# A change to a kernel

A Trainium2 kernel in raw Bass for eight cores. Each change is traced through the code before it is run; then its result is given, and at the end why.

## The inputs

From the reference program:

~~~python
kernel_name = 'mk_seq_preln_d1_jaxref_1024_4da2b6'
~~~

The reference program's inputs, by name, type and shape, before any split over the cores:

~~~text
L0_attn_hidden_states: float32 [8, 2048, 1024]
L0_attn_Wq: float32 [1024, 1024]
L0_attn_bq: float32 [1024]
L0_attn_Wk: float32 [1024, 1024]
L0_attn_bk: float32 [1024]
L0_attn_Wv: float32 [1024, 1024]
L0_attn_bv: float32 [1024]
L0_attn_Wo: float32 [1024, 1024]
L0_attn_bo: float32 [1024]
L0_ffn_wqkv: float32 [2, 1024, 1536]
L0_ffn_q_scale: float32 [2, 64]
L0_ffn_k_scale: float32 [2, 64]
L0_ffn_wo: float32 [2, 512, 1024]
L0_ffn_ln_g: float32 [2, 1024]
L0_ffn_ln_b: float32 [2, 1024]
L0_ffn_w1: float32 [2, 1024, 5460]
L0_ffn_b1: float32 [2, 5460]
L0_ffn_w2: float32 [2, 2730, 1024]
L0_ffn_b2: float32 [2, 1024]
~~~

## The kernel

This version passes the check below. Parts that the changes do not touch are left out, as marked.

~~~python
import contextlib
import numpy as np
import ml_dtypes
import concourse.bass as bass
import concourse.mybir as mybir
from concourse.bass_utils import run_bass_kernel_spmd
F32 = mybir.dt.float32
BF16 = mybir.dt.bfloat16
AF = mybir.ActivationFunctionType
ALU = mybir.AluOpType
AX = mybir.AxisListType
BF = ml_dtypes.bfloat16
N = 2048
DM = 1024
NT = 16
# ... lines 16 to 42 left out
def _inner_xpos_tables():
# ... lines 44 to 50 left out
    scale = base[None, :] ** power[:, None]
    scale = np.concatenate([scale, scale], -1)
    return (np.cos(freqs) * scale, np.sin(freqs) * scale,
            np.cos(freqs) / scale, np.sin(freqs) / scale)
# ... lines 55 to 65 left out
def host_constants():
# ... lines 67 to 76 left out
    c["mats"] = np.concatenate([np.eye(128), _two_heads(R_O.T), _two_heads(_rot_half_mat().T),
                                _two_heads(np.ones((64, 64))), np.full((128, 128), 1.0 / DM)],
# ... lines 79 to 134 left out
    def up(self, *key, by=1):
        self.count += by
        self.table[key] = self.count
        return self.handle, by
    def at(self, *key):
        return self.handle, self.table[key] if self.known else 1
# ... lines 141 to 149 left out
FIRST_UNIT = (0, 3, 8, 13)
LAST_UNIT = (2, 7, 12, 17)
def build_program(values, known):
# ... lines 153 to 172 left out
    stack = contextlib.ExitStack()
    def SB(name, shape, dt, where=stack):
        return where.enter_context(nc.sbuf_tensor(name, shape, dt)).ap()
    def PSUM(name, shape, dt):
        return stack.enter_context(nc.psum_tensor(name, shape, dt)).ap()
    def sem(name):
        return Sem(stack.enter_context(nc.semaphore(name)), values.setdefault(name, {}), known)
    def ring(name, n):
        return [sem(f"{name}{i}") for i in range(n)]
    with stack:
        SC = [PSUM("SC0", [128, 1024], F32), PSUM("SC1", [128, 1024], F32)]
        CX = PSUM("CX", [128, 1024], F32)
        FL = PSUM("FL", [128, 1024], F32)
        BANK = [t[:, h * 512:(h + 1) * 512] for t in (SC[0], SC[1], CX, FL) for h in range(2)]
        mats = SB("mats", [128, 640], BF16); matsf = SB("matsf", [128, 256], F32)
        idb, R_OT, R_IT, hsum, mean = [mats[:, i * 128:(i + 1) * 128] for i in range(5)]
        idf, swap = matsf[:, 0:128], matsf[:, 128:256]
        par = SB("params", [128, 160], F32)
        bq_sb, bk_sb = par[:, 0:8], par[:, 8:16]
        layers = lambda a, n: par[:, a:a + 2 * n].rearrange("p (l n) -> p l n", l=2)
# ... lines 193 to 198 stand in the diff
        nmean = SB("nmean", [128, 2], F32); nmr = SB("nmr", [128, 2], F32); lnv = SB("lnv", [128, 2], F32); rstd = SB("rstd", [128, 2], F32)
        qmax = SB("qmax", [128, 8], F32); qk2 = SB("qk2", [128, 2], F32)
        pmax = SB("pmax", [128, 4], F32); negB = SB("negB", [128, 2], F32)
        smax = SB("smax", [128, 4], F32); negBi = SB("negBi", [128, 2], F32)
        outer = contextlib.ExitStack()
        va = SB("va", [128, NT, 8, 3, 64], BF16, outer)
        qT = [SB(f"qT{i}", [128, N], BF16, outer) for i in range(2)]
        kT = [SB(f"kT{i}", [128, N], BF16, outer) for i in range(2)]
        SB("pad0", [128, 64], BF16, outer)
        hT = SB("hT", [128, DC, N], BF16, outer)
        SB("pad1", [128, 32], BF16, outer)
        cosO = SB("cosO", [128, N], BF16, outer); sinO = SB("sinO", [128, N], BF16, outer)
        qraw = [SB(f"qraw{i}", [128, 512], BF16, outer) for i in range(2)]
        sq = [SB(f"sq{i}", [128, 512], BF16, outer) for i in range(2)]
        t1 = [SB(f"t1_{i}", [128, 512], F32, outer) for i in range(2)]
        fourth = contextlib.ExitStack()
        xt3 = SB("xt3", [128, 1024], F32, fourth)
        fourth.close()
        t2 = [SB(f"t2_{i}", [128, 512], F32, outer) for i in range(2)]
        b_rep = SB("b_rep", [128, 1024], F32, outer)
        first = contextlib.ExitStack()
        wqk0 = SB("wqk0", [128, 2, 1024], BF16, first)
        first.close()
        E = [SB(f"E{i}", [128, 1024], BF16, outer) for i in range(4)]
# ... lines 223 to 228 stand in the diff
        SB("pad2", [128, 1024], BF16, outer)
        qks = SB("qks", [128, 256], F32, outer); qka = SB("qka", [128, 256], F32, outer)
        tiles = contextlib.ExitStack()
        xt = [SB(f"xt{i}", [128, 1024], F32, tiles) for i in range(3)]
        tiles.close()
        wqk = [SB(f"wqk{i + 1}", [128, 2, 1024], BF16, outer) for i in range(3)]
        outer.close()
        inner = contextlib.ExitStack()
        xfT = SB("xfT", [128, DC, 2052], F32, inner)
        xb = SB("xb", [128, DC, 2052], BF16, inner)
        tab = contextlib.ExitStack()
        cq8 = SB("cq8", [128, N], BF16, tab); sq8 = SB("sq8", [128, N], BF16, tab)
        ckb = SB("ckb", [128, N], BF16, tab); skb = SB("skb", [128, N], BF16, tab)
        tab.close()
# ... lines 243 to 245 left out
        att = contextlib.ExitStack()
        CAi = SB("CAi", [128, 512], F32, att); CBi = SB("CBi", [128, 512], F32, att)
        rdi = SB("rdi", [128, 512], F32, att)
        qri = [SB(f"qri{i}", [128, 512], BF16, att) for i in range(2)]
        wvi_st = contextlib.ExitStack()
        wvi = SB("wvi", [128, DC, 512], BF16, wvi_st)
        wvi_st.close()
        Ei = [SB(f"Ei{i}", [128, 2, 512], BF16, att) for i in range(4)]
        att.close()
        fin = contextlib.ExitStack()
        xr = [SB(f"xr{i}", [128, 1024], F32, fin) for i in range(4)]
        fin.close()
        hn = SB("hn", [128, DC, 1024], BF16, inner)
        vst = contextlib.ExitStack()
        last = contextlib.ExitStack()
# ... lines 261 to 264 left out
        last.close()
        vi = SB("vi", [128, 4, NT, 3, 64], BF16, vst)
        cxi = SB("cxi", [128, 4, N], BF16, vst)
        more = contextlib.ExitStack()
        w1 += [SB(f"w1_{i}", [128, 1024], BF16, more) for i in (5, 6)]
        more.close()
        qi1 = SB("qi1", [128, N], BF16, vst)
        wst = contextlib.ExitStack()
        qi0 = SB("qi0", [128, N], BF16, wst); ki0 = SB("ki0", [128, N], BF16, wst)
        wst.close()
        woi = SB("woi", [128, 4, 1024], BF16, vst)
        more = contextlib.ExitStack()
        w1 += [SB("w1_7", [128, 1024], BF16, more)]
        more.close()
# ... lines 279 to 281 left out
        vst.close()
# ... lines 283 to 286 left out
        rot_st = contextlib.ExitStack()
# ... lines 288 to 291 left out
        rot_st.close()
# ... lines 293 to 295 left out
        inner.close()
# ... lines 297 to 300 left out
        cst = sem("const_loaded"); idl = sem("idb_loaded"); ini = sem("memset_done"); vones = sem("va_ones")
        x_ld = ring("x_loaded", 8)
        bst = sem("row_stats"); rlv = sem("row_lnvar"); rrs = sem("row_rstd"); h_rdy = sem("h_ready")
        h_tp = sem("h_transposed"); hT_ev = sem("hT_evicted")
        wv_ld = ring("wv_loaded", 8); v_mm = sem("v_mm"); v_ev = sem("v_evicted")
        bvr = sem("bv_loaded")
# ... lines 307 to 310 left out
        def sp_ln1(e):
# ... lines 312 to 319 left out
            e.dma_start(b_rep, dw["bv_rep"]).then_inc(*bvr.up("bv", by=16))
# ... lines 321 to 327 left out
            e.dma_start(matsf, dconst["matsf"]).then_inc(*cst.up("matsf", by=16))
            e.dma_start(qks, dw["qks_rep"]).then_inc(*cst.up("all", by=16))
            for t in range(8, NT):
                sp_x_tile(e, t)
        V_ORDER = ([(t, 0) for t in range(4)] + [(t, 1) for t in range(4)]
                   + [(t, h) for t in range(4, NT) for h in range(2)])
        V_STEP = {th: n for n, th in enumerate(V_ORDER)}
        def dve_row_stats(e, ph, t, src):
            if t >= 2:
                e.wait_ge(*h_rdy.at(t - 2) if ph == 0 else h0_rdy.at(t - 2))
            for i in range(2):
                e.bn_stats(bns[:, t % 2, i * 6:(i + 1) * 6],
# ... lines 340 to 357 stand in the diff
            for t in range(NT + 5):
                if t < NT:
                    e.wait_ge(*x_ld[t % 8].at(t))
                    dve_row_stats(e, 0, t, XS[t % 8])
                s, r = divmod(t - 6, 4)
                for j in (2 * s, 2 * s + 1):
                    if r == 0 and 0 <= s < 4:
                        dve_qk_raw(e, 0, j)
                    elif r == 1 and 0 <= s < 4:
                        dve_qk_sin(e, 0, j)
                    elif r == 2 and 0 <= s < 4:
                        dve_qk_max(e, 0, j)
                if 5 <= t < NT + 5:
                    if t == 5:
                        e.wait_ge(*bvr.at("bv"))
                    dve_v_evict(e, 2 * t - 10)
                    dve_v_evict(e, 2 * t - 9)
            dve_bound(e, 0)
        def dve_v_evict(e, n):
            t, h = V_ORDER[n]
            e.wait_ge(*v_mm.at(n))
            pairs = lambda a: a.rearrange("p (a d) -> p a d", a=8)
            e.tensor_tensor(va[:, t, :, 2 * h, :], pairs(BANK[n % 4]), pairs(b_rep[:, h * 512:(h + 1) * 512]),
                            ALU.add).then_inc(*v_ev.up(n))
        def act_ln1(e):
            e.wait_ge(*ini.at("ln125"))
            e.activation(lnv[:, 0:1], eps5, AF.Ln).then_inc(*rlv.up("tables"))
# ... lines 385 to 397 stand in the diff
                                 scale=rstd[:, i:i + 1]).then_inc(*h_rdy.up(t))
                if t >= 1:
                    e.wait_ge(*h_tp.at(t - 1))
                    e.copy(hT[:, :, (t - 1) * 128:t * 128],
                           TP1[(t - 1) % 2].rearrange("p (c n) -> p c n", c=DC)).then_inc(*hT_ev.up(t - 1))
            act_bound(e, 0)
        TP1 = [BANK[4].bitcast(BF16), BANK[5].bitcast(BF16)]
        def pool_ln1(e):
            for h in range(2):
                for c in range(0, DC, 2):
                    e.dma_start(wvo[:, c:c + 2, h * 512:(h + 1) * 512],
                                dw["wv_r"][c:c + 2, :, h * 512:(h + 1) * 512].rearrange("c p n -> p c n")
# ... lines 410 to 421 left out
            vones.up("ones", by=0)
            for c in range(DC):
                if c == 0:
                    e.wait_ge(*v_mm.at(2 * NT - 1))
# ... lines 426 to 437 left out
        def pe_ln1(e):
            e.wait_ge(*idl.at("idb"))
            for t in range(NT + 4):
# ... lines 441 to 444 left out
                if t < NT:
# ... lines 446 to 452 left out
                if 3 <= t < NT + 3:
# ... lines 454 to 463 left out
        qk_mm = sem("qk_mm"); qk_raw = sem("qk_raw"); qk_rot = sem("qk_rot"); qk_sin = sem("qk_sin")
        qk_sq = sem("qk_squared"); qk_nrm = sem("qk_norm"); qk_max = sem("qk_max"); qk_out = sem("qk_out")
        bd_q = sem("bound_qk"); bd_p = sem("bound_prod"); bd_sw = sem("bound_swap")
        bd_m = sem("bound_max"); bd_l = sem("bound_ln"); bd_e = sem("bound_exp"); bd_n = sem("bound_neg")
        wo_ld = sem("wo_loaded")
# ... lines 469 to 493 left out
        def dve_qk_raw(e, g, j):
# ... lines 495 to 499 left out
            e.tensor_scalar(qraw[i], FLB[i], b, None, ALU.add, ALU.bypass).then_inc(*qk_raw.up(g, j, 0))
# ... lines 501 to 504 left out
            e.scalar_tensor_tensor(t1[i], FLB[i], b, cosO[:, s * 512:(s + 1) * 512], ALU.add,
                                   ALU.mult).then_inc(*qk_raw.up(g, j, 1))
# ... lines 507 to 509 left out
        def dve_qk_sin(e, g, j):
            s, i = divmod(j, 2)
            e.wait_ge(*qk_rot.at(g, j))
            e.tensor_tensor(t2[i], FLB[i], sinO[:, s * 512:(s + 1) * 512],
                            ALU.mult).then_inc(*qk_sin.up(g, j))
        def pool_qk_square(e, g, j):
# ... lines 516 to 521 left out
            e.tensor_tensor(sq[i], qraw[i], qraw[i], ALU.mult).then_inc(*qk_sq.up(g, j))
        def pool_qk_sum(e, g, j):
# ... lines 524 to 527 left out
            e.tensor_tensor((qT, kT)[i][g % 2][:, s * 512:(s + 1) * 512], t1[i], t2[i],
                            ALU.add).then_inc(*qk_out.up(g, j))
# ... lines 530 to 540 left out
        def dve_bound(e, g):
# ... lines 542 to 549 left out
            e.tensor_tensor(pmax[:, 0:1], qk2[:, 0:1], qk2[:, 1:2], ALU.mult).then_inc(*bd_p.up(g))
# ... lines 551 to 555 left out
            e.tensor_scalar(negB[:, g % 2:g % 2 + 1], pmax[:, 3:4], -1.0, None, ALU.mult,
                            ALU.bypass).then_inc(*bd_n.up(g))
# ... lines 558 to 560 left out
        def act_bound(e, g):
            e.wait_ge(*bd_m.at(g))
            e.activation(pmax[:, 2:3], pmax[:, 1:2], AF.Ln).then_inc(*bd_l.up(g))
            e.wait_ge(*bd_l.at(g))
            e.activation(pmax[:, 3:4], pmax[:, 2:3], AF.Exp, bias=ln125, scale=0.5).then_inc(*bd_e.up(g))
        sc_mm = sem("scores"); ex = sem("exp"); cx_mm = sem("ctx_mm"); cx_ev = sem("ctx_evicted")
        dn_a = sem("den_a_moved"); dn_b = sem("den_b_moved"); dn_r = sem("den_recip"); cx_out = sem("ctx_out")
        def pe_score(e, g, n):
            s, kc = divmod(n, 16)
# ... lines 570 to 573 left out
            for h in range(2):
                p = slice(64 * h, 64 * h + 64)
                m = e.matmul(SC[n % 2][:, h * 512:(h + 1) * 512], kT[g % 2][p, kc * 128:(kc + 1) * 128],
# ... lines 577 to 580 left out
        def pe_ctx(e, g, n):
            s, kc = divmod(n, 16)
            e.wait_ge(*ex.at(g, n))
            for h in range(2):
                if kc == 0 and (g or s):
                    e.wait_ge(*cx_ev.at(*((g, s - 1) if s else (g - 1, 3)), h))
                m = e.matmul(CX[:, h * 512:(h + 1) * 512], v_ones(va, kc, g, h),
                             E[n % 4][:, h * 512:(h + 1) * 512], start=kc == 0, stop=kc == 15)
            if kc == 15:
                m.then_inc(*cx_mm.up(g, s))
        def pe_outer(e):
            e.wait_ge(*v_ev.at(2 * NT - 1))
            e.wait_ge(*vones.at("ones"))
# ... lines 594 to 616 left out
        def act_exp(e, g, n):
# ... lines 618 to 620 left out
            e.activation(E[n % 4], SC[n % 2], AF.Exp, bias=negB[:, g % 2:g % 2 + 1],
                         scale=0.125).then_inc(*ex.up(g, n))
# ... lines 623 to 636 left out
        def dve_ctx_evict(e, g, s):
            e.wait_ge(*cx_mm.at(g, s))
            if g or s:
                e.wait_ge(*cx_out.at(*(g, s - 1, 1) if s else (g - 1, 3, 1)))
            e.tensor_copy(CA, CX[:, 0:512]).then_inc(*cx_ev.up(g, s, 0))
            e.tensor_copy(CB, CX[:, 512:1024]).then_inc(*cx_ev.up(g, s, 1))
        def dve_ctx_recip(e, g, s, part):
            e.wait_ge(*dn_a.at(g, s))
            e.wait_ge(*dn_b.at(g, s))
            c = slice(part * 128, (part + 1) * 128)
            e.reciprocal(rden[:, c], lden[:, c]).then_inc(*dn_r.up(g, s, part))
        def dve_ctx_scale(e, g, s):
            e.wait_ge(*dn_r.at(g, s, 3))
            for h, c in ((0, CA), (1, CB)):
                p = slice(64 * h, 64 * h + 64)
                e.tensor_tensor(ctxT[p, g, s * 512:(s + 1) * 512], c[p, :], rden[p, :],
                                ALU.mult).then_inc(*cx_out.up(g, s, h))
# ... lines 654 to 683 left out
        bor = sem("bo_loaded"); xbo = sem("x_plus_bo"); wo_mm = sem("wo_mm"); x1 = sem("x1_sum")
        x1_st = ring("x1_stored", 4); xo_ld = ring("x_again", 4); h0_rdy = sem("h0_ready"); h0_tp = sem("h0_transposed")
        xf_ev = sem("xf_evicted"); xb_rdy = sem("xb_ready"); col0 = sem("col0_zero")
        tab_ld = sem("tables_loaded")
        def sp_tables(e, l):
            for sb, nm in ((cq8, "cq8"), (sq8, "sq8"), (ckb, "ckb"), (skb, "skb")):
                e.dma_start(sb, dconst[nm]).then_inc(*tab_ld.up(l, by=16))
        XT = xt + [xt3]
        def sp_x_again(e, t):
            if t >= 4:
                e.wait_ge(*x1_st[t % 4].at(t - 4))
                e.wait_ge(*h0_rdy.at(t - 4))
            e.dma_start(XT[t % 4], x_d[t * 128:(t + 1) * 128, :]).then_inc(*xo_ld[t % 4].up(t, by=16))
        def sp_oproj(e):
            e.wait_ge(*v_ev.at(2 * NT - 1))
            e.dma_start(b_rep, dw["bo_rep"]).then_inc(*bor.up("bo", by=16))
            for g in range(DC):
# ... lines 701 to 717 stand in the diff
            pool_wvi(e, 0)
# ... lines 719 to 729 stand in the diff
                    e.tensor_copy(xb[:, :, n:n + 128], xfT[:, :, n:n + 128]).then_inc(*xb_rdy.up(t - 3))
        def pe_oproj(e):
            for t in range(NT + 2):
                if t < NT:
                    for h in range(2):
                        if t >= 2:
                            e.wait_ge(*x1.at(t - 2, h))
                        if t % 4 == 0 and h == 0:
                            e.wait_ge(*cx_out.at(7, t // 4, 1))
                        for c in range(DC):
                            if t == 0 and h == 0:
                                e.wait_ge(*wo_ld.at(DC - 1))
                            m = e.matmul(SC[t % 2][:, h * 512:(h + 1) * 512], ctxT[:, c, t * 128:(t + 1) * 128],
                                         wvo[:, c, h * 512:(h + 1) * 512], start=c == 0, stop=c == 7)
                        m.then_inc(*wo_mm.up(t, h))
                if t >= 2:
                    e.wait_ge(*h0_rdy.at(t - 2))
                    if t >= 4:
                        e.wait_ge(*xf_ev.at(t - 4, 1))
                    elif t == 2:
# ... lines 750 to 779 stand in the diff
                        n = 1 + (t - 2) * 128
                        e.copy(xfT[:, 4 * i:4 * i + 4, n:n + 128],
                               (CX, FL)[t % 2][:, i * 512:(i + 1) * 512].rearrange(
                                   "p (c n) -> p c n", c=4)).then_inc(*xf_ev.up(t - 2, i))
# ... lines 784 to 790 stand in the diff
        nbi = sem("inner_bound")
        def dve_inner_bound(e):
            e.wait_ge(*cst.at("all"))
            e.tensor_scalar(qka, qks, -1.0, None, ALU.mult, ALU.bypass).then_inc(*nbi.up("neg"))
            e.wait_ge(*nbi.at("neg"))
            e.tensor_tensor(qka, qka, qks, ALU.max).then_inc(*nbi.up("abs"))
            e.wait_ge(*nbi.at("abs"))
            e.tensor_reduce(smax, qka.rearrange("p (a d) -> p a d", a=4), AX.X,
                            ALU.max).then_inc(*nbi.up("max"))
            e.wait_ge(*nbi.at("max"))
            e.scalar_tensor_tensor(negBi, smax[:, 0:4:2], -8.0, smax[:, 1:4:2], ALU.mult,
                                   ALU.mult).then_inc(*nbi.up("all"))
        def pool_wvi(e, l):
            for c in range(DC):
                e.dma_start(wvi[:, c, :], dw["wv_i"][l, c]).then_inc(*wvi_ld.up(l, by=16))
        def pool_wqi(e, l, h):
            p, i = divmod(h, 2)
            if h >= 3:
                e.wait_ge(*qi_mm.at(l, (h - 3) // 2, 6 + (h - 3) % 2))
            slot = (8 * l + h) % 3
            e.dma_start(wqi[slot], dw["wqkv_qk"][l, 4 * i + p]).then_inc(*wqi_ld[slot].up(l, h, by=16))
        def pool_woi(e, l):
# ... lines 813 to 824 stand in the diff
                    e.wait_ge(*x1.at(NT - 1, 1))
                e.wait_ge(*xb_rdy.at(t))
            elif t == 0:
                e.wait_ge(*w2_xb.at(l - 1, 0, 7, 1))
            elif t == 8:
                e.wait_ge(*w2_xb.at(l - 1, 1, 7, 1))
            if t >= 4:
                e.wait_ge(*(vi_evA, vi_evB)[t % 2].at(l, t - 4))
            for c in range(DC):
                if t == 0 and c == 0:
                    e.wait_ge(*wvi_ld.at(l))
                m = e.matmul(BANK[t % 4], XB(c, t * 128, 128), wvi[:, c, :], start=c == 0, stop=c == 7)
            m.then_inc(*vi_mm.up(l, t))
        def vi_parts(t):
            return vi[:, :, t, 0:3:2, :], BANK[t % 4].rearrange("p (h a d) -> p a h d", h=2, a=4)
# ... lines 840 to 847 left out
        def pe_qi_proj(e, l, p, j, c0, c1):
            s, i = divmod(j, 2)
            before = prev_pair(l, p, j)
            if c0 == 0:
                if j < 2:
                    e.wait_ge(*wqi_ld[(8 * l + j % 2 + 2 * p) % 3].at(l, 2 * p + i))
                    if p == 0:
                        e.wait_ge(*(w2_add.at(l - 1, 1, 7, 1) if l else xf_ev.at(NT - 1, 1)))
# ... lines 856 to 869 left out
        def dve_qi_raw(e, l, p, j):
# ... lines 871 to 877 left out
            e.scalar_tensor_tensor(u1[i], FLB[i], (qs_sb, ks_sb)[i][:, l:l + 1],
                                   (cq8, ckb)[i][:, s * 512:(s + 1) * 512], ALU.mult,
                                   ALU.mult).then_inc(*qi_raw.up(l, p, j))
# ... lines 881 to 883 left out
        def dve_qi_sin(e, l, p, j):
# ... lines 885 to 889 left out
            e.scalar_tensor_tensor(u2[i], FLB[i], (qsr_sb, ksr_sb)[i][:, l:l + 1],
                                   (sq8, skb)[i][:, s * 512:(s + 1) * 512], ALU.mult,
                                   ALU.mult).then_inc(*qi_sin.up(l, p, j))
        def pool_qi_square(e, l, p, j):
# ... lines 894 to 897 left out
            e.tensor_tensor(sqi[j % 2], qri[j % 2], qri[j % 2], ALU.mult).then_inc(*qi_sq.up(l, p, j))
# ... lines 899 to 902 left out
        def act_qi_rnorm(e, l, p, j):
# ... lines 904 to 907 left out
            e.activation(rn[j % 2], FLB[j % 2], AF.Ln, bias=eps18).then_inc(*qi_ln.up(l, p, j))
            e.wait_ge(*qi_ln.at(l, p, j))
            e.activation(rn[j % 2], rn[j % 2], AF.Exp, scale=-0.5).then_inc(*qi_rn.up(l, p, j))
        def pool_qi_sum(e, l, p, j):
            e.wait_ge(*qi_sin.at(l, p, j))
            e.tensor_tensor(u1[j % 2], u1[j % 2], u2[j % 2], ALU.add).then_inc(*qi_sum.up(l, p, j))
        def dve_qi_out(e, l, p, j):
# ... lines 915 to 919 left out
            e.tensor_tensor((qi, ki)[i][p % 2][:, s * 512:(s + 1) * 512], u1[i], rn[i],
                            ALU.mult).then_inc(*qi_out.up(l, p, j))
# ... lines 922 to 961 left out
        si_mm = sem("inner_scores"); ei = sem("inner_exp"); msk = sem("inner_masked")
        ci_mm = sem("inner_ctx_mm"); ci_ev = sem("inner_ctx_evicted"); di_l = sem("inner_den_ln")
        di_r = sem("inner_den_recip"); ci_out = sem("inner_ctx_out")
        wi_mm = sem("inner_wo_mm"); wi_add = sem("inner_wo_added"); wi_xb = sem("inner_wo_xb")
        wi_xa = sem("inner_wo_xb_act")
        def unit(M):
            p, m = divmod(M, 18)
            s, u = SLICE_UNITS[m]
            parts = [(4 * (s - (w == "prev")) + c, q0, n, col, w)
                     for w, c, q0, n, col in (UNITS if s else UNITS0)[u]]
            width = max(col + n for _, _, n, col, _ in parts)
            return p, m, s, parts, width
        def exps(M):
            return (El if M >= 54 else Ei)[M % 4]
        def ctx_bufs(p):
            return (CAl, CBl, rdl) if p == 3 else (CAi, CBi, rdi)
        def pe_iscore(e, l, M):
            p, m, s, parts, width = unit(M)
            if M >= 2:
                e.wait_ge(*ei.at(l, M - 2))
            else:
                e.wait_ge(*vi_evA.at(l, NT - 2))
                e.wait_ge(*vi_evB.at(l, NT - 1))
            if m in FIRST_UNIT:
                e.wait_ge(*qi_out.at(l, p, 2 * s + 1))
            for kc, q0, n, col, w in parts:
                for h in range(2):
                    r = slice(64 * h, 64 * h + 64)
                    q = s * 512 + q0
                    i = e.matmul(SC[M % 2][:, h * 512 + col:h * 512 + col + n],
                                 ki[p % 2][r, kc * 128:(kc + 1) * 128], qi[p % 2][r, q:q + n],
                                 start=True, stop=True)
            i.then_inc(*si_mm.up(l, M))
        def act_iexp(e, l, M):
            p, m, s, parts, width = unit(M)
# ... lines 997 to 999 left out
            src = SC[M % 2].rearrange("p (h n) -> p h n", h=2)
            e.activation(exps(M)[:, :, 0:width], src[:, :, 0:width], AF.Exp,
                         bias=negBi[:, l:l + 1]).then_inc(*ei.up(l, M))
        def pool_mask(e, l, M):
            p, m, s, parts, width = unit(M)
            e.wait_ge(*ei.at(l, M))
            E4 = exps(M).rearrange("p h (b n) -> p h b n", b=4)
            blocks = [(w, col // 128 if w == "same" else (col + n) // 128 - 1)
                      for _, _, n, col, w in parts]
            for k, (w, b) in enumerate(blocks):
                sign = 1 if w == "same" else -1
                e.affine_select(E4[:, :, b, :], E4[:, :, b, :], [[0, 2], [sign, 128]], ALU.is_ge, 0.0,
                                base=0, channel_multiplier=-sign).then_inc(*msk.up(l, M, k))
            msk.up(l, M, by=0)
        def pe_ictx(e, l, M):
            p, m, s, parts, width = unit(M)
# ... lines 1016 to 1029 stand in the diff
            e.wait_ge(*ci_mm.at(l, p, s))
            before = (l, p, s - 1) if s else (l, p - 1, 3) if p else None
            if before:
                e.wait_ge(*ci_out.at(*before, 1))
                e.wait_ge(*di_r.at(*before))
            CAi, CBi, _ = ctx_bufs(p)
            e.tensor_copy(CAi, CX[:, 0:512]).then_inc(*ci_ev.up(l, p, s, 0))
            e.tensor_copy(CBi, CX[:, 512:1024]).then_inc(*ci_ev.up(l, p, s))
        def act_irecip(e, l, p, s):
            before = (l, p, s - 1) if s else (l, p - 1, 3) if p else None
# ... lines 1040 to 1058 stand in the diff
        SUM_UNITS = {54 + 13: 0, 54 + 14: 1}
        def pe_iwo(e, l, s, c):
            if c == 0:
                e.wait_ge(*ci_out.at(l, 3, s, 1))
            if s == 0 and c == 0:
                e.wait_ge(*woi_ld.at(l))
            if s == 1 and c < 2:
                e.wait_ge(*(ln_mu, ln_vr)[c].at(l, 0))
            elif s or c >= 2:
                e.wait_ge(*wi_add.at(*(l, s, c - 2) if c >= 2 else (l, s - 1, c + 6)))
            for p in range(4):
                m = e.matmul(FLB[c % 2], woi[:, p, c * 128:(c + 1) * 128],
                             cxi[:, p, s * 512:(s + 1) * 512], start=p == 0, stop=p == 3)
            m.then_inc(*wi_mm.up(l, s, c))
        def dve_iwo_add(e, l, s, c):
            e.wait_ge(*wi_mm.at(l, s, c))
            x = xfT[:, c, 1 + s * 512:1 + (s + 1) * 512]
            e.tensor_tensor(x, FLB[c % 2], x, ALU.add).then_inc(*wi_add.up(l, s, c))
        def pool_iwo_cast(e, l, s, c):
            e.wait_ge(*wi_add.at(l, s, c))
            sl = slice(1 + s * 512, 1 + (s + 1) * 512)
            e.tensor_copy(xb[:, c, sl], xfT[:, c, sl]).then_inc(*wi_xb.up(l, s, c))
# ... lines 1081 to 1102 left out
                if M >= 3:
                    pe_ictx(e, l, M - 3)
        def dve_iattn(e, l):
            for M in range(72):
                p, m = divmod(M, 18)
                i, odd = divmod(m, 2)
                if p < 3 and not odd and i >= 1:
                    dve_qi_raw(e, l, p + 1, i - 1)
                if p < 3 and odd and i >= 1:
                    dve_qi_sin(e, l, p + 1, i - 1)
                if p < 3 and not odd and i >= 2:
                    dve_qi_out(e, l, p + 1, i - 2)
                if p >= 1 and m == 0:
# ... lines 1116 to 1131 stand in the diff
                    dve_ln_center(e, l, 0, M - 54 - 16)
                    dve_ln_scale(e, l, 0, M - 54 - 16)
        def act_iattn(e, l):
            for M in range(72):
                p, m = divmod(M, 18)
                i, odd = divmod(m, 2)
                act_iexp(e, l, M)
# ... lines 1139 to 1147 stand in the diff
                    act_square(e, l, 0, 2 * (M - 63) + 1)
                if M == 54 + 14:
                    act_ln_ms(e, l, 0)
                    act_ln_rstd(e, l, 0)
                if M == 54 + 16:
                    act_iwo_cast(e, l, 0)
                    act_iwo_cast(e, l, 1)
                if M == 54 + 17:
# ... lines 1156 to 1162 stand in the diff
                if p < 3 and not odd and i >= 1:
                    pool_qi_square(e, l, p + 1, i - 1)
                pool_mask(e, l, M)
                if p < 3 and odd and i >= 1:
                    pool_qi_sum(e, l, p + 1, i - 1)
                if p < 2 and m >= 16 and 2 * p + m - 11 < 8:
                    pool_wqi(e, l, 2 * p + m - 11)
                if p == 3 and m == 1:
                    pool_woi(e, l)
                if p == 3 and m == 3:
                    e.wait_ge(*qi_sin.at(l, 3, 7))
                    for k in range(5):
                        pool_w1(e, l, 0, k)
# ... lines 1176 to 1178 left out
        ln_x2 = sem("ln_squared"); ln_sm = sem("ln_sums"); ln_sx = sem("ln_sum_x"); ln_mu = sem("ln_mean"); ln_ms = sem("ln_mean_sq")
        ln_vr = sem("ln_var"); ln_ln = sem("ln_var_ln"); ln_rs = sem("ln_rstd")
        ln_xc = sem("ln_centered"); ln_xd = sem("ln_centered_dve"); ln_xm = sem("ln_scaled"); hn_rdy = sem("hn_ready")
# ... lines 1182 to 1188 left out
        def ln_bank(s):
            return FL if s in (0, 3) else CX
        def pe_ln_sums(e, l, s, part):
# ... lines 1192 to 1195 left out
            for c in range(DC):
                if part:
                    e.wait_ge(*ln_x2.at(l, s, c))
                m = e.matmul(ps, mean, x2[c] if part else XB(c, s * 512, 512), start=c == 0, stop=c == 7)
# ... lines 1200 to 1203 left out
        def dve_ln_var(e, l, s):
# ... lines 1205 to 1211 left out
            e.scalar_tensor_tensor(rs[s % 2], ps[:, 512:1024], 1e-5, rs[s % 2], ALU.add,
                                   ALU.subtract).then_inc(*ln_vr.up(l, s))
# ... lines 1214 to 1218 left out
        def act_ln_rstd(e, l, s):
            e.wait_ge(*ln_vr.at(l, s))
            e.activation(rs[s % 2], rs[s % 2], AF.Ln).then_inc(*ln_ln.up(l, s))
            e.wait_ge(*ln_ln.at(l, s))
            e.activation(rs[s % 2], rs[s % 2], AF.Exp, scale=-0.5).then_inc(*ln_rs.up(l, s))
# ... lines 1224 to 1234 left out
        def ln_center(e, l, ms, k):
# ... lines 1236 to 1243 left out
            return e.tensor_tensor(ln_xcb(ms, k), XF(c, s * 512, 512), mu[s % 2], ALU.subtract)
# ... lines 1245 to 1248 left out
        def dve_ln_scale(e, l, ms, k):
# ... lines 1250 to 1252 left out
            e.tensor_tensor(ln_xcb(ms, k), ln_xcb(ms, k), rs[s % 2], ALU.mult).then_inc(*ln_xm.up(l, s, c))
        def act_ln_out(e, l, ms, k):
# ... lines 1255 to 1258 left out
            e.activation(hn[:, c, (s % 2) * 512:(s % 2 + 1) * 512], ln_xcb(ms, k), AF.Identity,
                         bias=lnb_sb[:, l, c:c + 1], scale=lng_sb[:, l, c:c + 1]).then_inc(*hn_rdy.up(l, s, c))
# ... lines 1261 to 1273 left out
        def dve_iwo_rest(e, l):
            dve_ln_center(e, l, 0, 2)
            dve_ln_scale(e, l, 0, 2)
            dve_ictx_evict(e, l, 3, 3)
# ... lines 1278 to 1283 left out
            dve_ictx_scale(e, l, 3, 3)
# ... lines 1285 to 1330 left out
        w1_ld = ring("w1_loaded", 5); f_a = sem("ffn_a"); f_g = sem("ffn_g"); f_gl = sem("ffn_gelu")
        f_h = sem("ffn_h"); w2_ld = ring("w2_loaded", 5); w2_mm = sem("ffn_out"); w2_add = sem("ffn_added")
        w2_xb = sem("ffn_xb"); w2_hd = sem("ffn_w2_half"); h2_z = sem("h2_zero")
# ... lines 1334 to 1352 left out
        def pool_w2(e, l, ms, k):
            slot = ((2 * l + ms) * 16 + k) % 5
            if k >= 5:
                e.wait_ge(*(w2_mm.at(l, ms, (k - 5) // 2) if k % 2 == 0 else w2_hd.at(l, ms, k - 5)))
            elif ms:
                e.wait_ge(*w2_mm.at(l, 0, 7))
# ... lines 1359 to 1364 left out
        def pe_ffn_unit(e, l, ms, n):
            u, hf = FFN_ORDER[ms][n]
            for i, f in ((0, f_a), (1, f_g))[:1 if u == NU - 1 else 2]:
                k = 2 * u + i
                ps = SC[i][:, n % 2 * 512:(n % 2 + 1) * 512]
# ... lines 1370 to 1381 left out
        def act_ffn_unit(e, l, ms, n):
            u, hf = FFN_ORDER[ms][n]
            b = slice(n % 2 * 512, (n % 2 + 1) * 512)
            if n >= 2:
                e.wait_ge(*f_h.at(l, ms, *FFN_ORDER[ms][n - 2]))
            if u < NU - 1:
                e.wait_ge(*f_g.at(l, ms, u, hf))
                e.activation(gg[n % 2], SC[1][:, b], AF.Gelu,
                             bias=b1g_sb[:, l, u:u + 1]).then_inc(*f_gl.up(l, ms, u, hf))
            else:
                e.wait_ge(*f_a.at(l, ms, u, hf))
                e.activation(gg[n % 2][0:64, :], SC[0][64:128, b], AF.Gelu,
                             bias=b1g_sb[64:128, l, u:u + 1]).then_inc(*f_gl.up(l, ms, u, hf))
        def dve_ffn_unit(e, l, ms, n):
            u, hf = FFN_ORDER[ms][n]
            b = slice(n % 2 * 512, (n % 2 + 1) * 512)
            e.wait_ge(*f_gl.at(l, ms, u, hf))
            e.wait_ge(*f_a.at(l, ms, u, hf))
            r = slice(0, 64 if u == NU - 1 else 128)
            if u == NU - 1:
                e.wait_ge(*h2_z.at(l))
            e.scalar_tensor_tensor(h2[r, u, hf * 512:(hf + 1) * 512], SC[0][r, b], b1a_sb[r, l, u:u + 1],
                                   gg[n % 2][r, :], ALU.add, ALU.mult).then_inc(*f_h.up(l, ms, u, hf))
# ... lines 1405 to 1440 left out
        def w2_bank(gq, hf):
            return (CX, FL)[gq % 2][:, hf * 512:(hf + 1) * 512]
        def pe_ffn_out(e, l, ms):
            for gq in range(DC):
# ... lines 1445 to 1450 left out
                for hb in range(2):
# ... lines 1452 to 1454 left out
                    for hf in range(2):
# ... lines 1456 to 1461 left out
                        if hb == 1:
                            m.then_inc(*w2_mm.up(l, ms, gq, hf))
                        elif hf == 1:
                            m.then_inc(*w2_hd.up(l, ms, k))
                w2_mm.up(l, ms, gq, by=0)
        def dve_ffn_out(e, l, ms):
            for gq in range(DC):
                for hf in range(2):
                    e.wait_ge(*w2_mm.at(l, ms, gq, hf))
                    n = 1 + ms * 1024 + hf * 512
                    x = xfT[:, gq, n:n + 512]
                    e.scalar_tensor_tensor(x, w2_bank(gq, hf), b2_sb[:, l, gq:gq + 1], x, ALU.add,
                                           ALU.add).then_inc(*w2_add.up(l, ms, gq, hf))
# ... lines 1475 to 1482 left out
        def pool_ffn_out(e, l, ms):
# ... lines 1484 to 1504 left out
            elif l == 0:
                e.wait_ge(*w2_mm.at(0, 1, 7))
                for h in range(3):
                    pool_wqi(e, 1, h)
        xr_ld = ring("x1_reloaded", 4); f_tp = sem("out_transposed"); f_o = sem("out_added")
        o_st = ring("out_stored", 4)
        def sp_final(e):
            e.wait_ge(*f_a.at(1, 1, NU - 1, 1))
            for t in range(NT + 2):
                if t < NT:
# ... lines 1515 to 1521 left out
            for t in range(NT - 4, NT):
                e.wait_ge(*o_st[t % 4].at(t))
        def pe_final(e):
            for t in range(NT):
# ... lines 1526 to 1530 left out
                for c in range(DC):
                    m = e.transpose(SC[t % 2][:, c * 128:(c + 1) * 128],
                                    xfT[:, c, 1 + t * 128:1 + (t + 1) * 128], idf)
                m.then_inc(*f_tp.up(t))
        def dve_final(e):
            for t in range(NT):
                e.wait_ge(*xr_ld[t % 4].at(t))
                e.wait_ge(*f_tp.at(t))
                for h in range(2):
                    sl = slice(h * 512, (h + 1) * 512)
                    e.tensor_tensor(xr[t % 4][:, sl], SC[t % 2][:, sl], xr[t % 4][:, sl],
                                    ALU.add).then_inc(*f_o.up(t, h))
        with nc.Block() as block:
            @block.tensor
            def _(e):
# ... lines 1546 to 1557 left out
            def _(e):
# ... lines 1559 to 1571 left out
            def _(e):
# ... lines 1573 to 1583 left out
            def _(e):
# ... lines 1585 to 1595 left out
            def _(e):
# ... lines 1597 to 1625 left out
~~~

## The check

Each version is built for the chip and then run in the instruction-level simulator with its race detector on. The run must end, and the outputs must be finite and agree with the reference within bounds. A version can fail by a data race, a semaphore race, a deadlock, NaN or inf, wrong values, a read of memory that it has not written, or a refusal by the build. The simulator fills memory that was never written with NaN and refuses most reads of bytes that still belong to an earlier tile.

## Change 1, to the kernel above

~~~diff
--- before.py
+++ after.py
@@ -193,6 +193,7 @@
         b1a_sb, b1g_sb, b2_sb = layers(16, NU), layers(60, NU), layers(104, 8)
         lng_sb, lnb_sb = layers(120, 8), layers(136, 8)
         qs_sb, qsr_sb, ks_sb, ksr_sb = [par[:, a:a + 2] for a in (152, 154, 156, 158)]
+        ones = SB("ones", [128, 64], BF16)
         eps5 = SB("eps5", [128, 1], F32); eps18 = SB("eps18", [128, 1], F32)
         ln125 = SB("ln125", [128, 1], F32)
         bns = SB("bns", [128, 2, 12], F32); bnm = SB("bnm", [128, 2, 2], F32)
@@ -223,6 +224,9 @@
         ctxT = SB("ctxT", [128, DC, N], BF16, outer)
         wvo = SB("wvo", [128, DC, 1024], BF16, outer)
         h0 = SB("h0", [128, 1024], F32, outer)
+        fourth = contextlib.ExitStack()
+        h0s = [h0, SB("h0b", [128, 1024], F32, fourth)]
+        fourth.close()
         CA = SB("CA", [128, 512], F32, outer); CB = SB("CB", [128, 512], F32, outer)
         lden = SB("lden", [128, 512], F32, outer); rden = SB("rden", [128, 512], F32, outer)
         h1 = [h0.bitcast(BF16)[:, i * 1024:(i + 1) * 1024] for i in range(2)]
@@ -340,18 +344,23 @@
                            src[:, i * 512:(i + 1) * 512]).then_inc(*bst.up(ph, t, i))
             e.wait_ge(*bst.at(ph, t, 1))
             e.bn_aggr(bnm[:, t % 2, :], bns[:, t % 2, :]).then_inc(*bst.up(ph, t))
-            if ph == 0:
-                e.wait_ge(*bst.at(ph, t))
-                e.tensor_scalar(nmean[:, t % 2:t % 2 + 1], bnm[:, t % 2, 0:1], -1.0, None, ALU.mult,
-                                ALU.bypass).then_inc(*bst.up(ph, t, "neg"))
+            e.wait_ge(*bst.at(ph, t))
+            e.tensor_scalar(nmean[:, t % 2:t % 2 + 1], bnm[:, t % 2, 0:1], -1.0, None, ALU.mult,
+                            ALU.bypass).then_inc(*bst.up(ph, t, "neg"))
         def act_row_rstd(e, ph, t):
             e.wait_ge(*bst.at(ph, t))
             e.activation(lnv[:, t % 2:t % 2 + 1], bnm[:, t % 2, 1:2], AF.Ln,
                          bias=eps5).then_inc(*rlv.up(ph, t))
             e.wait_ge(*rlv.at(ph, t))
-            e.activation(rstd[:, t % 2:t % 2 + 1], lnv[:, t % 2:t % 2 + 1], AF.Exp,
-                         scale=-0.5).then_inc(*rrs.up(ph, t))
+            i = t % 2
+            e.activation(rstd[:, i:i + 1], lnv[:, i:i + 1], AF.Exp, scale=-0.5).then_inc(*rrs.up(ph, t))
+            e.wait_ge(*bst.at(ph, t, "neg"))
+            e.wait_ge(*rrs.at(ph, t))
+            e.activation(nmr[:, i:i + 1], rstd[:, i:i + 1], AF.Identity,
+                         scale=nmean[:, i:i + 1]).then_inc(*rrs.up(ph, t, "mean"))
+            e.wait_ge(*rrs.at(ph, t, "mean"))
         def dve_ln1(e):
+            e.memset(ones, 1.0).then_inc(*ini.up("ones"))
             e.memset(eps5, 1e-5).then_inc(*ini.up("eps5"))
             e.memset(eps18, 1e-18).then_inc(*ini.up("eps18"))
             e.memset(ln125, float(np.log(0.125))).then_inc(*ini.up("ln125"))
@@ -385,13 +394,8 @@
             e.wait_ge(*rlv.at("tables"))
             for t in range(NT + 1):
                 if t < NT:
+                    i = t % 2
                     act_row_rstd(e, 0, t)
-                    i = t % 2
-                    e.wait_ge(*bst.at(0, t, "neg"))
-                    e.wait_ge(*rrs.at(0, t))
-                    e.activation(nmr[:, i:i + 1], rstd[:, i:i + 1], AF.Identity,
-                                 scale=nmean[:, i:i + 1]).then_inc(*rrs.up(0, t, "mean"))
-                    e.wait_ge(*rrs.at(0, t, "mean"))
                     if t >= 2:
                         e.wait_ge(*h_tp.at(t - 2))
                     e.activation(h1[i], XS[t % 8], AF.Identity, bias=nmr[:, i:i + 1],
@@ -701,17 +705,23 @@
                 for s in range(4):
                     sp_den(e, g, s)
                     if g == 7 and s == 0:
-                        for t in range(3):
-                            sp_x_again(e, t)
                         e.wait_ge(*qk_out.at(7, 7))
                         e.wait_ge(*qk_nrm.at(7, 7))
+                        for t in range(4):
+                            sp_x_again(e, t)
                         sp_tables(e, 0)
             for t in range(NT):
-                if t + 3 < NT:
+                if 4 <= t + 3 < NT:
                     sp_x_again(e, t + 3)
                 e.wait_ge(*x1.at(t, 1))
                 e.dma_start(x1s_d[t * 128:(t + 1) * 128, :], XT[t % 4]).then_inc(*x1_st[t % 4].up(t, by=16))
+        def pool_x_bo(e, t):
+            e.wait_ge(*xo_ld[t % 4].at(t))
+            e.tensor_tensor(XT[t % 4], XT[t % 4], b_rep, ALU.add).then_inc(*xbo.up(t))
         def pool_oproj(e):
+            e.wait_ge(*bor.at("bo"))
+            for t in range(4):
+                pool_x_bo(e, t)
             e.wait_ge(*cx_mm.at(7, 3))
             e.memset(xfT[:, :, 0:1], 0.0).then_inc(*col0.up("xf"))
             e.memset(xb[:, :, 0:1], 0.0).then_inc(*col0.up("xb"))
@@ -719,11 +729,9 @@
             e.wait_ge(*cx_out.at(7, 3, 1))
             for h in range(3):
                 pool_wqi(e, 0, h)
-            e.wait_ge(*bor.at("bo"))
-            for t in range(NT + 3):
-                if t < NT:
-                    e.wait_ge(*xo_ld[t % 4].at(t))
-                    e.tensor_tensor(XT[t % 4], XT[t % 4], b_rep, ALU.add).then_inc(*xbo.up(t))
+            for t in range(1, NT + 3):
+                if 4 <= t < NT:
+                    pool_x_bo(e, t)
                 if t >= 3:
                     e.wait_ge(*xf_ev.at(t - 3, 1))
                     n = 1 + (t - 3) * 128
@@ -750,30 +758,29 @@
                         e.wait_ge(*cx_ev.at(7, 3, 1))
                     for c in range(DC):
                         m = e.transpose((CX, FL)[t % 2][:, c * 128:(c + 1) * 128],
-                                        h0[:, c * 128:(c + 1) * 128], idf)
+                                        h0s[t % 2][:, c * 128:(c + 1) * 128], idf)
                     m.then_inc(*h0_tp.up(t - 2))
         def dve_oproj(e):
-            for t in range(NT + 1):
-                if t < NT:
-                    e.wait_ge(*xbo.at(t))
-                    for h in range(2):
-                        e.wait_ge(*wo_mm.at(t, h))
-                        sl = slice(h * 512, (h + 1) * 512)
-                        e.tensor_tensor(XT[t % 4][:, sl], SC[t % 2][:, sl], XT[t % 4][:, sl],
-                                        ALU.add).then_inc(*x1.up(t, h))
-                    e.wait_ge(*x1.at(t, 1))
-                    dve_row_stats(e, 1, t, XT[t % 4])
-                if t >= 1:
-                    e.wait_ge(*rrs.at(1, t - 1))
-                    if t >= 2:
-                        e.wait_ge(*h0_tp.at(t - 2))
-                    e.tensor_scalar(h0, XT[(t - 1) % 4], bnm[:, (t - 1) % 2, 0:1],
-                                    rstd[:, (t - 1) % 2:(t - 1) % 2 + 1], ALU.subtract,
-                                    ALU.mult).then_inc(*h0_rdy.up(t - 1))
+            for t in range(NT):
+                e.wait_ge(*xbo.at(t))
+                for h in range(2):
+                    e.wait_ge(*wo_mm.at(t, h))
+                    sl = slice(h * 512, (h + 1) * 512)
+                    e.tensor_tensor(XT[t % 4][:, sl], SC[t % 2][:, sl], XT[t % 4][:, sl],
+                                    ALU.add).then_inc(*x1.up(t, h))
+                e.wait_ge(*x1.at(t, 1))
+                dve_row_stats(e, 1, t, XT[t % 4])
         def act_oproj(e):
             for t in range(NT + 2):
                 if t < NT:
+                    i = t % 2
                     act_row_rstd(e, 1, t)
+                    if t == 1:
+                        e.wait_ge(*cx_out.at(7, 3, 1))
+                    if t >= 2:
+                        e.wait_ge(*h0_tp.at(t - 2))
+                    e.activation(h0s[i], XT[t % 4], AF.Identity, bias=nmr[:, i:i + 1],
+                                 scale=rstd[:, i:i + 1]).then_inc(*h0_rdy.up(t))
                 if t >= 2:
                     e.wait_ge(*h0_tp.at(t - 2))
                     for i in range(2):
@@ -784,7 +791,6 @@
         wvi_ld = sem("wvi_loaded"); wqi_ld = ring("wqi_loaded", 3)
         woi_ld = sem("woi_loaded")
         vi_mm = sem("vi_mm"); vi_evA = sem("vi_evicted_a"); vi_evB = sem("vi_evicted_b")
-        vi_one = sem("vi_ones")
         qi_mm = sem("qi_mm"); qi_raw = sem("qi_raw"); qi_rot = sem("qi_rot"); qi_sin = sem("qi_sin")
         qi_sq = sem("qi_squared"); qi_nrm = sem("qi_norm"); qi_ln = sem("qi_norm_ln")
         qi_rn = sem("qi_rnorm"); qi_sum = sem("qi_sum"); qi_out = sem("qi_out")
@@ -813,12 +819,6 @@
             e.wait_ge(*si_mm.at(l, 53))
             for p in range(4):
                 e.dma_start(woi[:, p, :], dw["wo_i"][l, p]).then_inc(*woi_ld.up(l, by=16))
-        def pool_vi_ones(e, l):
-            if l == 0:
-                e.wait_ge(*wo_mm.at(NT - 1, 1))
-            else:
-                e.wait_ge(*w2_mm.at(l - 1, 1, 7))
-            e.memset(vi[:, :, :, 1, :], 1.0).then_inc(*vi_one.up(l))
         def pe_vi(e, l, t):
             if l == 0:
                 if t == 0:
@@ -1016,14 +1016,14 @@
             e.wait_ge(*msk.at(l, M))
             if m == FIRST_UNIT[s] and (p or s):
                 e.wait_ge(*ci_ev.at(*(l, p, s - 1) if s else (l, p - 1, 3)))
-            if M == 0:
-                e.wait_ge(*vi_one.at(l))
             for k, (kc, q0, n, col, w) in enumerate(parts):
+                first, final = m == FIRST_UNIT[s], m == LAST_UNIT[s] and k == len(parts) - 1
                 for h in range(2):
-                    i = e.matmul(CX[:, h * 512 + q0:h * 512 + q0 + n], vi[:, p, kc, h:h + 2, :].rearrange("p a d -> p (a d)"),
-                                 exps(M)[:, h, col:col + n],
-                                 start=m == FIRST_UNIT[s],
-                                 stop=m == LAST_UNIT[s] and k == len(parts) - 1)
+                    e.matmul(CX[64 * h:64 * h + 64, q0:q0 + n], vi[:, p, kc, 2 * h, :],
+                             exps(M)[:, h, col:col + n], start=first, stop=final)
+                for h in range(2):
+                    i = e.matmul(CX[64 * h:64 * h + 64, 512 + q0:512 + q0 + n], ones,
+                                 exps(M)[:, h, col:col + n], start=first, stop=final)
             if m == LAST_UNIT[s]:
                 i.then_inc(*ci_mm.up(l, p, s))
         def dve_ictx_evict(e, l, p, s):
@@ -1040,19 +1040,16 @@
             e.wait_ge(*ci_ev.at(l, p, s))
             if before:
                 e.wait_ge(*ci_out.at(*before, 1))
-            CAi, CBi, rdi = ctx_bufs(p)
-            e.activation(rdi[0:64, :], CAi[64:128, :], AF.Ln).then_inc(*di_l.up(l, p, s, 0))
-            e.activation(rdi[64:128, :], CBi[0:64, :], AF.Ln).then_inc(*di_l.up(l, p, s, 1))
-            e.wait_ge(*di_l.at(l, p, s, 1))
+            _, CBi, rdi = ctx_bufs(p)
+            e.activation(rdi, CBi, AF.Ln).then_inc(*di_l.up(l, p, s))
+            e.wait_ge(*di_l.at(l, p, s))
             e.activation(rdi, rdi, AF.Exp, scale=-1.0).then_inc(*di_r.up(l, p, s))
         def dve_ictx_scale(e, l, p, s):
             e.wait_ge(*di_r.at(l, p, s))
             e.wait_ge(*ci_ev.at(l, p, s))
-            CAi, CBi, rdi = ctx_bufs(p)
-            for h, c in ((0, CAi), (1, CBi)):
-                r = slice(64 * h, 64 * h + 64)
-                e.tensor_tensor(cxi[r, p, s * 512:(s + 1) * 512], c[r, :], rdi[r, :],
-                                ALU.mult).then_inc(*ci_out.up(l, p, s, h))
+            CAi, _, rdi = ctx_bufs(p)
+            e.tensor_tensor(cxi[:, p, s * 512:(s + 1) * 512], CAi, rdi, ALU.mult).then_inc(*ci_out.up(l, p, s, 1))
+        EVICT = (5, 11, 15, 3)
         WO_UNITS = {54 + 8 + i: [(0, 2 * i), (0, 2 * i + 1)] for i in range(4)}
         WO_UNITS.update({54 + 15: [(1, 0), (1, 1)], 54 + 16: [(1, 2), (1, 3), (1, 4)],
                          54 + 17: [(1, 5), (1, 6), (1, 7)]})
@@ -1116,16 +1113,15 @@
                     dve_qi_out(e, l, p, 7)
                 for s, c in WO_UNITS.get(M, ()):
                     dve_iwo_add(e, l, s, c)
+                if p >= 1 and m == EVICT[3]:
+                    dve_ictx_evict(e, l, p - 1, 3)
+                if p >= 1 and m == EVICT[3] + 2:
+                    dve_ictx_scale(e, l, p - 1, 3)
                 for s in range(3):
-                    if m == LAST_UNIT[s] + 3:
+                    if m == EVICT[s]:
                         dve_ictx_evict(e, l, p, s)
-                    if m == LAST_UNIT[s] + 5 or m == 17 and s == 2:
-                        if m <= 17 and (m == LAST_UNIT[s] + 5):
-                            dve_ictx_scale(e, l, p, s)
-                if p >= 1 and m == 2:
-                    dve_ictx_evict(e, l, p - 1, 3)
-                if p >= 1 and m == 4:
-                    dve_ictx_scale(e, l, p - 1, 3)
+                    if m == EVICT[s] + 2:
+                        dve_ictx_scale(e, l, p, s)
                 if M == 54 + 14:
                     dve_ln_var(e, l, 0)
                 if M >= 54 + 16:
@@ -1139,9 +1135,9 @@
                 if p < 3 and odd and i >= 1:
                     act_qi_rnorm(e, l, p + 1, i - 1)
                 for s in range(3):
-                    if m == LAST_UNIT[s] + 4:
+                    if m == EVICT[s] + 1:
                         act_irecip(e, l, p, s)
-                if p >= 1 and m == 3:
+                if p >= 1 and m == EVICT[3] + 1:
                     act_irecip(e, l, p - 1, 3)
                 if 54 + 9 <= M < 54 + 13:
                     act_square(e, l, 0, 2 * (M - 63))
@@ -1156,7 +1152,6 @@
                     act_iwo_cast(e, l, 2)
                     act_ln_out(e, l, 0, 0)
         def pool_iattn(e, l):
-            pool_vi_ones(e, l)
             for M in range(72):
                 p, m = divmod(M, 18)
                 i, odd = divmod(m, 2)
~~~

### Trace

1. The hunks, in order.
 - `ones` [128,64] BF16, 128 bytes, is added among the static tensors.
 - `h0b` [128,1024] F32 is opened on `fourth` and closed before `CA`, so it lies on `CA` and `CB`.
 - `dve_row_stats` now makes `nmean` in both phases, and `act_row_rstd` now makes `nmr`. `ones` gets a memset on `ini`.
 - `act_ln1` loses the moved lines.
 - SP loads tiles 0 to 3 after the `qk_out`/`qk_nrm` waits. Pool adds the bias to tiles 0 to 3 first.
 - The `h0` normalisation moves from DVE to ACT with two buffers.
 - `vi_one` and `pool_vi_ones` go.
 - `pe_ictx` writes contexts to CX columns 0:512 and denominators to 512:1024. The reciprocal and scale become full-height.
 - `EVICT` = (5, 11, 15, 3) reschedules evict, reciprocal and scale.

2. Does SBUF still hold? Outer bytes: va 49152, qT and kT 16384, pad0 128, hT 32768, pad1 64, cos/sin 8192, qraw and sq 4096, t1 4096, t2 4096, b_rep 4096, E 8192, ctxT 32768, wvo 16384, h0 4096, CA/CB 4096, lden/rden 4096, pad2 2048, qks/qka 2048, wqk 12288. The sum is 209088. The static tensors printed are 2944 for mats, matsf and par, 244 for the small ones, and 128 for `ones`, so 3316. The total is 212404 against about 208 KiB (about 212,800), the usable size the Trainium skill gives. That leaves about 400 bytes, and about 100 if each small tensor is padded to 32 bytes. The inner total has left-out lines; it grows by 128.

3. Is `ones` written before PE reads it? The memset raises `ini` first; eps5, eps18 and ln125 follow, so `ini.at("ln125")` is 4 where it was 3. ACT waits for it before producing `h_rdy`, and PE's transposes depend on the normalised rows. All four increments must have landed, so PE is ordered through ACT.

4. Is `h0b` safe over CA/CB? `h0b` is 4096 bytes, CA plus CB also 4096. ACT first writes it at t = 1, after `e.wait_ge(*cx_out.at(7, 3, 1))`, the last increment of the last scale. That scale follows the reciprocals, which follow both denominator moves, so no CA/CB reader remains. At t = 0 only `h0` is written. Could `wqi` lie there? Its declaration is left out. Three [128,1024] BF16 slots would be 6144 bytes, which is lden, rden and pad2 exactly, but this is only suggestive.

5. Handshake on `h0s`. ACT at t = 2 waits `h0_tp.at(0)` before rewriting `h0s[0]`; PE at its t = 2 issues both `wo_mm(2, h)`, then waits `h0_rdy(0)`, then transposes `h0s[0]`. PE at t = 4 waits `xf_ev(0, 1)`, which ACT gives at its t = 2. At t = 16 and 17 only the transposes and evictions of tiles 14 and 15 remain. No cycle forms. The inner `for i in range(2)` reuses `i`, yet `i = t % 2` is set again on each trip.

6. Statistics slots. For tile t, DVE waits `h0_rdy.at(t - 2)` before `bn_stats`, hence before rewriting `bnm` and `nmean`. ACT waits `bst(1, t)` before `lnv`, so its rewrites of `rstd` and `nmr` follow the activation of t - 2. Inside ACT each producer is awaited: `rlv`, `rrs`, then `rrs "mean"`. The removed DVE wait on `rrs` protected the `tensor_scalar` that went with it.

7. Tile loads. xt3 lies on t2 (4096 bytes each). Tile 3 is loaded after `qk_out.at(7, 7)`, which is raised by the last reader of t2. SP's loop at t = 0 skips tile 3, and at t = 1 loads tile 4 after `x1_st(0)` and `h0_rdy(0)`. At t = 12 it loads tile 15. Each tile is loaded once, and `h0_rdy` now also covers ACT's read of XT.

8. Pool's order. `bor` and `xo_ld` 0 to 3 come from SP without needing `cx_mm(7, 3)`. At t = 3 Pool waits `xf_ev(0, 1)`, needing ACT's t = 2, so `xbo(2)`: already given. At t = 4 it adds tile 4, whose load needs `h0_rdy(0)` only. In the middle, t = 10 adds tile 10 and casts tile 7, needing ACT's t = 9 and `xbo(9)`. Progress holds to t = 18.

9. Removed Pool waits. `wo_mm(15, 1)` no longer stands in `pool_iattn`, but Pool has passed `xf_ev(15, 1)`, which follows PE's transposes after that matmul. For layer 1, Pool has waited `w2_mm(0, 1, 7)`. Slot 1 of `vi` is now unwritten; does anything read it? The matmul takes `vi[:, p, kc, 2 * h, :]`, slots 0 and 2, which `vi_parts` fills.

10. The new matmuls. Stationary is 128 x 64, moving 128 x n, output 64 partitions from 0 or 64. Both starts are legal column-tile starts. Head 0 occupies quadrants 0 and 1, head 1 quadrants 2 and 3. Would head 1's start clear head 0's bits in the same bank? The Trainium skill's PSUM page says the zero region is the bank times the quadrants written, so the two groups are independent. The start flags over parts keep their old pattern; the `UNITS` tables are left out. `ci_mm` rides on the unit's last matmul, and the skill's TensorE page says matmuls complete in program order.

11. Values. Formerly head 0 gave [v, ones] and head 1 [ones, v]; the new banks give contexts for both heads in CAi and matching denominators in CBi at the same partitions. Ln, Exp with scale -1 and one product give the quotient. `ci_out(..., 1)` still exists as a key, and `di_l(l, p, s)` is awaited before Exp. Left-out lines might use a dropped key; no printed one does.

12. Schedule. `pe_ictx(M - 3)` stands last in PE's trip, so `ci_mm` comes at m = 5, 10, 15 and the next 2. Evicts at 5, 11, 15 and 3 follow. First units need `ci_ev` at PE trips 6, 11, 16 and 3.
 - Trip 11: DVE does `dve_qi_sin(p + 1, 4)`, then evicts. PE must have issued that rotation before `pe_ictx` of trip 11. The rotation's trip is left out. Similarly `dve_qi_sin(p + 1, 0)` stands before the evict at m = 3.
 - At M = 65, `dve_iwo_add` of chunks 6 and 7 precedes the evict. If their matmuls share that trip, as `WO_UNITS` implies, they stand before `pe_ictx`.

13. Buffer reuse in that schedule. Scales fall at 7, 13, 17 and 5. At m = 5 the previous pair's scale is written above the `s` loop, so `ci_out(p - 1, 3, 1)` precedes the evict that awaits it. Its `di_r` comes from ACT at m = 4. The remaining evicts at 11, 15 and 3 follow scales at 7, 13 and 17. For p = 3, chunk 0's output products start at m = 8, after the scale at 7, and slice 1's at 15 after 13.

14. No fault follows from the printed lines. The riskiest new access is ACT's write of `h0b` over CA/CB, closed by the `cx_out.at(7, 3, 1)` wait at t = 1. What remains open is the left-out placement of `wqi` and of PE's rotation. The forecast is that the version passes.

Verdict before the run: it passes the check (chance of passing: 82 in 100).

### Result

The version passed the check. It also gave the right result on a Trainium2 chip.

## Why change 1 passed

A near version deadlocked:

~~~text
DeadlockException: Deadlock detected!
simulate(): machine quiescent with 5 timeline(s) still parked — deadlock:
  Core 0: DVE waits for an instruction of its own.
  Core 0: DVE is stuck at I-15442 (EventSemaphore, just before kernel.py:1036): inner_ctx_out (Sem205) is 3 and must be >= 4. DVE I-15448 (TensorTensor, kernel.py:1051) would add 1, but comes 6 instructions after this wait, on the same engine; 28 more instructions would add to it.
[cut]
~~~

From that version to this one:

~~~diff
--- before.py
+++ after.py
@@ -1114,4 +1114,8 @@
                 for s, c in WO_UNITS.get(M, ()):
                     dve_iwo_add(e, l, s, c)
+                if p >= 1 and m == EVICT[3]:
+                    dve_ictx_evict(e, l, p - 1, 3)
+                if p >= 1 and m == EVICT[3] + 2:
+                    dve_ictx_scale(e, l, p - 1, 3)
                 for s in range(3):
                     if m == EVICT[s]:
@@ -1119,8 +1123,4 @@
                     if m == EVICT[s] + 2:
                         dve_ictx_scale(e, l, p, s)
-                if p >= 1 and m == EVICT[3]:
-                    dve_ictx_evict(e, l, p - 1, 3)
-                if p >= 1 and m == EVICT[3] + 2:
-                    dve_ictx_scale(e, l, p - 1, 3)
                 if M == 54 + 14:
                     dve_ln_var(e, l, 0)
~~~

The place most easily broken is the `m = 5` trip of `dve_iattn`. With `EVICT = (5, 11, 15, 3)`, slice 0's eviction (`m == EVICT[s]`) and the previous pair's last scale (`m == EVICT[3] + 2`) now share that trip. Before its copies, `dve_ictx_evict(e, l, p, 0)` has `e.wait_ge(*ci_out.at(*before, 1))`, where `before` is `(l, p - 1, 3)`. Only `dve_ictx_scale(e, l, p - 1, 3)` raises that count, on the same in-order DVE stream. The passing version writes the scale above the `for s in range(3)` loop.

The near version writes it below. Its message fits exactly: DVE waits for its own instruction, `inner_ctx_out` is 3 and must be at least 4, and the TensorTensor that would add 1 comes 6 instructions later. Each scale now adds one, so slices 0 to 2 of pair 0 give 3 and slice 3 gives 4. Two layers of 16 scales make 32: 3 done, this one, and 28 more.

The kernel before the change had the scale at `m == 4` and this eviction at `LAST_UNIT[0] + 3 = 5`, so separate trips protected it. The deciding rule comes from the code, confirmed by the message: on one stream, the increment must precede the wait.

The trace in hindsight. The forecast was right. Step 13 decided it: it names the shared trip `m = 5`, the count `ci_out(p - 1, 3, 1)` and the position above the `s` loop, which is the difference the near version lacks.

Step 8 is false where tile 4's "load needs `h0_rdy(0)` only": `sp_x_again(e, 4)` also waits `x1_st` of tile 0, and SP first waits `x1.at(0, 1)`. These come earlier in the flow, so no cycle forms.

The `wqi` remark in step 4 was a guess over left-out lines, and step 12 left the rotation's place open. The pass settles both for the simulator; the chip run gave the right result as well.

To carry over. When a schedule table moves evictions and scales into the same loop trip on one engine, check within the trip that the instruction raising a count is written before the wait on it, including the carry-over from the previous pair.
